# A change to a kernel

A Trainium2 kernel in raw Bass. Each change is traced through the code before it is run; then its result is given, and at the end why.

## The kernel

This version passes the check below. Parts that the changes do not touch are left out, as marked.

~~~python
from contextlib import ExitStack
import concourse.bass as bass
from concourse import mybir
F32 = mybir.dt.float32
F32R = mybir.dt.float32r
BF16 = mybir.dt.bfloat16
I32 = mybir.dt.int32
U32 = mybir.dt.uint32
ALU = mybir.AluOpType
ACT = mybir.ActivationFunctionType
AX = mybir.AxisListType
P = 128
BANK = 512
MASKED = -1e30
LN_EPS = 1e-5
class Shapes:
    def __init__(self, x, w_k, w_g, w_1):
        self.T, self.D = x.shape[1], x.shape[2]
        self.H, self.DH = w_k.shape[0], w_k.shape[1]
        self.NT = self.T // P
        self.NC = self.T // BANK
        self.TPC = BANK // P
        self.PAIRS = self.H * self.DH // P
        self.HL = 16
        self.E, self.GD = w_g.shape
        self.FCH = w_1.shape[2] // P
        self.SLOTS = -(-(self.NT + self.E - 1) // 4) * 4
def make_identity(pool, tile, done, ready):
    pool.memset(tile, 0.0).then_inc(done, 1)
    pool.wait_ge(done, 1)
    pool.affine_select(out=tile, in_=tile, compare_op=ALU.not_equal, fill=1.0, base=0,
                       pattern=[[-1, P]], channel_multiplier=1).then_inc(ready, 1)
def attention(nc, shp, keep, x_in, w_k, w_q, w_v, w_o, fetch):
# ... lines 34 to 43 stand in the diff
        return row(u) // TPC + 1
    def width(u, c):
        return min(BANK, (row(u) + 1) * P - c * BANK)
# ... lines 47 to 73 stand in the diff
        for w in range(UNITS + 1):
            ns = chunks(w) if w < UNITS else 0
            ne = chunks(w - 1) if w else 0
            opens = w % 4 == 1 and w > 4
            fill = []
            if opens:
                j = w // 4 - 1
                lens = [max(chunks(u) if u < UNITS else 0, chunks(u - 1)) for u in range(w, w + 4)]
                items = back_of(j)
                fill = [rest[:2], rest[2:3], rest[3:4], rest[4:]] if len(rest) > 2 else [rest]
                if j < STEPS - 2 and chunks(4 * (j + 2)) == NC:
                    items, rest = items[:-LATE], items[-LATE:]
# ... lines 86 to 109 stand in the diff
        def sb(name, shape, dt=F32):
            return ctx.enter_context(nc.sbuf_tensor("at_" + name, shape, dt))
        sems = []
        def sem(name):
            sems.append(nc.alloc_semaphore("at_" + name))
# ... lines 115 to 144 stand in the diff
        s_c0, s_c1, s_c2, s_const = sem("s_c0"), sem("s_c1"), sem("s_c2"), sem("s_const")
# ... lines 146 to 186 stand in the diff
                pool.memset(maskb[:, :], 0.0).then_inc(s_c2, 1)
# ... lines 188 to 194 stand in the diff
                        last = pool.tensor_copy(fix[:, :], wT[n][:, bass.ds(pair, 1), :].rearrange("d a f -> d (a f)"))
                    last.then_inc(s_wfix, 1)
                projection_weights(0)
                with pool.Fori(0, PAIRS - 1) as pair:
                    pool.wait_ge(s_proj, N_PJ * (pair + 1))
                    projection_weights(pair + 1)
            @block.vector
            def _(dve):
                dve.wait_ge(s_xin, 16)
# ... lines 204 to 206 left out
                    dve.wait_ge(s_stat, t + 1)
                    dve.bn_aggr(mv[:, t, :], stats[:, t, :]).then_inc(s_aggr, 1)
                dve.wait_ge(s_std, 1)
                dve.reciprocal(rstd[:, :], rstd[:, :]).then_inc(s_rstd, 1)
                dve.wait_ge(s_rstd, 1)
                for t in range(NT):
                    dve.tensor_scalar(xn[:, t, :], x[:, t, :], mv[:, t, 0:1], rstd[:, t:t + 1],
                                      ALU.subtract, ALU.mult).then_inc(s_xn, 1)
                def run(items, pair, made):
# ... lines 216 to 258 stand in the diff
                            dve.wait_ge(s_acc2, STEPS * pair + j + 2)
                            for t in (2 * j, 2 * j + 1):
                                last = dve.bn_stats(stats[:, t, :], x[:, t, :])
                            last.then_inc(s_stat, 1)
                            dve.wait_ge(s_stat, NT + j + 1)
# ... lines 264 to 280 stand in the diff
                with dve.Fori(0, PAIRS - 1) as pair:
                    run(order, pair, pair + 1)
                run(last_order, PAIRS - 1, PAIRS)
            @block.scalar
            def _(act):
                act.wait_ge(s_aggr, NT)
                act.activation(rstd[:, :], mv[:, :, 1], ACT.Sqrt, bias=keep["eps"][:, 0:1]).then_inc(s_std, 1)
# ... lines 288 to 337 stand in the diff
                            last.then_inc(s_hi, 1)
# ... lines 339 to 365 stand in the diff
                def free_bank(use, pair, made):
                    same = [u for u in range(len(BANKS)) if BANKS[u] == BANKS[use]]
                    before = max([u for u in same if u < use], default=None)
                    if before is None:
                        before, made = max(same), made - 1
                    if before >= V_FIRST:
                        pe.wait_ge(s_v, N_V * made + before - V_FIRST + 1)
# ... lines 373 to 436 stand in the diff
                                free_bank(N_SC + i, pair, made)
                            pe.matmul(ring[(N_SC + i) % RING][:, :], (wk_fix, wq_fix)[kind][:, :], xnT[:, c * BANK:(c + 1) * BANK],
                                      start=True, stop=True).then_inc(s_proj, 1)
                        elif it[0] == "vproject":
                            m = it[1]
                            free_bank(V_FIRST + m, pair, made)
                            bank = ring[BANKS[V_FIRST + m]]
                            wv = wT["v"][:, bass.ds(made, 1), :].rearrange("d a f -> d (a f)")
                            for b in range(TPC):
                                t = m * TPC + b
                                last = pe.matmul(bank[:, b * P:(b + 1) * P], xnT[:, t * P:(t + 1) * P], wv, start=True, stop=True)
                            last.then_inc(s_vproj, 1)
                run(opening, 0, 0, True)
                with pe.Fori(0, PAIRS - 1) as pair:
                    run(order, pair, pair + 1, False)
                run(last_order, PAIRS - 1, PAIRS, False)
        nc.clear_and_free_semaphores(sems)
        nc.all_engine_barrier()
def layernorm_steps(keep, shp, stats, mv, rstd, s_stat, s_aggr, s_std, s_rstd):
    x = keep["x"]
    def on_vector(dve):
# ... lines 458 to 463 left out
        dve.reciprocal(rstd[:, :], rstd[:, :]).then_inc(s_rstd, 1)
        dve.wait_ge(s_rstd, 1)
    def on_scalar(act):
        act.wait_ge(s_aggr, shp.NT)
        act.activation(rstd[:, :], mv[:, :, 1], ACT.Sqrt, bias=keep["eps"][:, 0:1]).then_inc(s_std, 1)
    return on_vector, on_scalar
def skewed(eng, tiles, ring, offsets, emit):
    deepest = max(offsets.values())
    head = -(-(deepest + ring) // ring) * ring
    def peeled(steps):
        for n in steps:
            for stage, off in offsets.items():
                if 0 <= n - off < tiles:
# ... lines 477 to 485 left out
def ffn(nc, shp, keep, tag, w_red, w_g, scratch_in, scratch_out, has_stats, out=None):
    T, D, NT, NC, TPC = shp.T, shp.D, shp.NT, shp.NC, shp.TPC
    E, GD, FCH, SLOTS = shp.E, shp.GD, shp.FCH, shp.SLOTS
    x, ident, wall = keep["x"], keep["ident"], keep["wall"]
# ... lines 490 to 492 left out
    with ExitStack() as ctx:
        def sb(name, shape, dt=F32):
            return ctx.enter_context(nc.sbuf_tensor(tag + name, shape, dt))
        sems = []
        def sem(name):
            sems.append(nc.alloc_semaphore(tag + name))
            return sems[-1]
        ps = [ctx.enter_context(nc.psum_tensor(f"{tag}ps{i}", [P, BANK], F32)) for i in range(8)]
        stats, rstd, mv = sb("stats", [P, NT, 6]), sb("rstd", [P, NT]), keep["mv"]
        xn, xnT = sb("xn", [P, NT, D + 1]), sb("xnT", [D, T])
# ... lines 503 to 510 left out
        over, tiles, ends, starts = sb("over", [P, E, NT]), sb("tiles", [P, E]), sb("ends", [P, E]), sb("starts", [P, E])
# ... lines 512 to 520 left out
        s_stat, s_aggr, s_std, s_rstd = sem("s_stat"), sem("s_aggr"), sem("s_std"), sem("s_rstd")
        s_gin, s_xn, s_xnTp, s_xnT = sem("s_gin"), sem("s_xn"), sem("s_xnTp"), sem("s_xnT")
        s_wg, s_wgsq, s_wgn, s_wgTp, s_wgT = sem("s_wg"), sem("s_wgsq"), sem("s_wgn"), sem("s_wgTp"), sem("s_wgT")
        s_gateP, s_gate, s_lg, s_sub, s_ex = sem("s_gateP"), sem("s_gate"), sem("s_lg"), sem("s_sub"), sem("s_ex")
        s_hot, s_rank, s_chain, s_pos, s_slot = sem("s_hot"), sem("s_rank"), sem("s_chain"), sem("s_pos"), sem("s_slot")
        s_ids, s_ready, s_scat, s_wgr, s_sum, s_out = sem("s_ids"), sem("s_ready"), sem("s_scat"), sem("s_wgr"), sem("s_sum"), sem("s_out")
        s_xs = [sem(f"s_xs{k}") for k in range(U)]
        s_xsTp, s_xsT, s_w, s_h, s_gelu, s_y, s_ys = (sem(n) for n in ("s_xsTp", "s_xsT", "s_w", "s_h", "s_gelu", "s_y", "s_ys"))
        s_store = [sem(f"s_store{k}") for k in range(U)]
        s_got = [sem(f"s_got{c}") for c in range(NC)]
# ... lines 531 to 537 left out
        with nc.Block() as block:
            @block.sync
            def _(sp):
                sp.dma_start(wred[:, :], w_red).then_inc(s_gin, 16)
                sp.dma_start(wg[:, :], w_g).then_inc(s_wg, 16)
                sp.wait_ge(s_scat, 16 * NT)
                def emit(stage, turn, c):
                    s, k = U * turn + c, c % U
                    if static_tile(turn, c) is None or c >= U:
                        sp.wait_ge(s_xsT, s - U + 1)
                    sp.dma_start(xs[k][:, :], scratch_in[bass.ds(s * P, P), :]).then_inc(s_xs[k], 16)
                skewed(sp, SLOTS, U, {"load": 0}, emit)
                for k in range(U):
                    sp.wait_ge(s_store[k], 16 * (SLOTS // U))
                by_chunk = [ap.rearrange("(c t p) d -> c p t d", p=P, t=TPC) for ap in [scratch_out[0:T, :]] + ([] if out is None else [out])]
                for c in range(NC):
                    sp.dma_start(got[:, c * TPC:(c + 1) * TPC, :], by_chunk[0][c]).then_inc(s_got[c], 16)
# ... lines 555 to 560 left out
            def _(pool):
# ... lines 562 to 576 left out
            def _(dve):
# ... lines 578 to 599 left out
                def statistics(c):
                    rows = range(c * TPC, (c + 1) * TPC)
# ... lines 602 to 608 left out
                for c in range(NC):
                    if not has_stats and c + 1 < NC:
                        statistics(c + 1)
                    rows = slice(c * TPC, (c + 1) * TPC)
# ... lines 613 to 674 left out
            def _(act):
                for c in range(NC):
                    if not has_stats:
                        act.wait_ge(s_aggr, (c + 1) * TPC)
                    rows = slice(c * TPC, (c + 1) * TPC)
# ... lines 680 to 688 left out
                def emit(stage, turn, c):
# ... lines 690 to 692 left out
                    for f in range(FCH):
                        last = act.activation(hT[k][:, f, :], ps[2 + c % 2][:, f * P:(f + 1) * P], ACT.Gelu,
                                              bias=wfix[k][:, B1.start + f:B1.start + f + 1])
# ... lines 696 to 698 left out
            def _(pe):
# ... lines 700 to 749 left out
def linear_attention(nc, shp, keep, w_qkv, b_qkv, w_out, b_out):
    D, NT = shp.D, shp.NT
# ... lines 752 to 756 left out
    x, ident = keep["x"], keep["ident"]
    with ExitStack() as ctx:
        def sb(name, shape, dt=F32):
            return ctx.enter_context(nc.sbuf_tensor("li_" + name, shape, dt))
# ... lines 761 to 763 left out
        def sem(name):
            sems.append(nc.alloc_semaphore("li_" + name))
            return sems[-1]
        sums_ps = ctx.enter_context(nc.psum_tensor("li_sums", [P, 3 * BANK], F32))
        xT_ps, z_ps, qT_ps, st_ps, y_ps = (ctx.enter_context(nc.psum_tensor("li_" + n, [P, BANK], F32))
# ... lines 769 to 779 left out
        xn, xT = pair("xn", [P, D]), pair("xT", [D, P])
# ... lines 781 to 787 left out
        s_c, s_const, s_init = sem("s_c"), sem("s_const"), sem("s_init")
        s_stat, s_aggr, s_std, s_rstd = sem("s_stat"), sem("s_aggr"), sem("s_std"), sem("s_rstd")
        s_wTp, s_wT, s_dcopy = sem("s_wTp"), sem("s_wT"), sem("s_dcopy")
        s_xn, s_xTp, s_xT, s_z, s_neg, s_ex, s_v, s_qk = (sem(n) for n in ("s_xn", "s_xTp", "s_xT", "s_z", "s_neg", "s_ex", "s_v", "s_qk"))
# ... lines 792 to 798 left out
        with nc.Block() as block:
            @block.sync
            def _(sp):
# ... lines 802 to 806 left out
            def _(pool):
# ... lines 808 to 823 left out
                def emit(stage, turn, c):
                    t, k = U * turn + c, c % U
                    if stage == "bias":
                        pool.wait_ge(s_xn, t + 1)
                        rows = x[:, bass.ds(t, 1), :].rearrange("p a d -> p (a d)")
# ... lines 829 to 844 left out
            def _(dve):
                ln_vector(dve)
                dve.wait_ge(s_const, 2 * U + 3)
                def emit(stage, turn, c):
                    t, k = U * turn + c, c % U
                    if stage == "norm":
                        rows = x[:, bass.ds(t, 1), :].rearrange("p a d -> p (a d)")
                        mean = mv[:, bass.ds(t, 1), 0:1].rearrange("p a b -> p (a b)")
                        dve.tensor_scalar(xn[k][:, :], rows, mean, rstd[:, bass.ds(t, 1)], ALU.subtract, ALU.mult).then_inc(s_xn, 1)
                    elif stage == "y":
                        dve.wait_ge(s_out, t + 1)
                        dve.wait_ge(s_xb, t + 1)
                        rows = x[:, bass.ds(t, 1), :].rearrange("p a d -> p (a d)")
# ... lines 858 to 879 left out
            def _(act):
# ... lines 881 to 908 left out
            def _(pe):
# ... lines 910 to 963 left out
def prepare(nc, shp, keep, f_w1, f_b1, f_w2, f_b2, scratch_ins):
    E, FCH, D, NT, SLOTS = shp.E, shp.FCH, shp.D, shp.NT, shp.SLOTS
# ... lines 966 to 968 left out
    with nc.Block() as block:
        @block.vector
        def _(dve):
# ... lines 972 to 978 left out
        def _(pool):
# ... lines 980 to 992 left out
    def fetch(sp):
        sp.wait_ge(s_z, 2)
        for scratch in scratch_ins:
            rows = scratch.rearrange("(s p) d -> p s d", p=P)
# ... lines 997 to 1007 left out
def bass_hybrid_layers(nc, a_x, w_k, w_q, w_v, w_o, b_wqkv, b_bqkv, b_wout, b_bout,
                       f_wred, f_wg, f_w1, f_b1, f_w2, f_b2, out):
    shp = Shapes(a_x, w_k, f_wg, f_w1)
    NT, D, E = shp.NT, shp.D, shp.E
# ... lines 1012 to 1014 left out
    with ExitStack() as ctx:
        def sb(name, shape, dt=F32):
            return ctx.enter_context(nc.sbuf_tensor(name, shape, dt))
        keep = {
            "x": sb("x", [P, NT, D]), "ident": sb("ident", [P, P]), "eps": sb("eps", [P, 1]), "zeros": sb("zeros", [P, D]),
            "wall": sb("wall", [P, E, 2 * hid + shp.FCH + D]),
            "wall_cols": (slice(0, hid), slice(hid, 2 * hid), slice(2 * hid, 2 * hid + shp.FCH),
                          slice(2 * hid + shp.FCH, 2 * hid + shp.FCH + D)),
            "restart": sb("restart", [P, E, NT]), "full": sb("full", [P, E, NT]), "prio": sb("prio", [P, NT, E]),
            "slots": sb("slots", [1, shp.SLOTS, E]), "unused": sb("unused", [P, shp.SLOTS], U32), "mv": sb("mv", [P, NT, 2]), "ones8": sb("ones8", [P, E]),
            "before": sb("before", [P, P], BF16), "all": sb("all", [P, P], BF16),
        }
        for n in ("s_z", "s_c", "s_scratch", "s_wall"):
            keep[n] = ctx.enter_context(nc.semaphore(n))
# ... lines 1029 to 1037 left out
def kernel(**inputs):
# ... lines 1039 to 1044 left out
    for name in _INS:
        a = _np.ascontiguousarray(inputs[name])
        arrays[f"in_{name}_dram"] = a
        args.append(nc.dram_tensor(f"in_{name}_dram", a.shape, _mybir.dt.from_np(a.dtype), kind="ExternalInput").ap())
    for i, (shape, dtype) in enumerate(_OUTS):
        dt = _mybir.dt.from_np(_np.dtype(dtype))
        args.append(nc.dram_tensor(f"out_{i}_dram", shape, dt, kind="ExternalOutput").ap())
# ... lines 1052 to 1055 left out
~~~

## The check

Each version is built for the chip and then run in the instruction-level simulator with its race detector on. The run must end, and the outputs must be finite and agree with the reference within bounds. A version can fail by a data race, a semaphore race, a deadlock, NaN or inf, wrong values, a read of memory that it has not written, or a refusal by the build. The simulator fills memory that was never written with NaN and refuses most reads of bytes that still belong to an earlier tile. The race detector takes semaphore waits and drains, with what follows from them, as order. Queue order serves between TensorE's matmuls and transposes, except in the row-tile case below; on another engine it does not order a compute instruction's write after an earlier compute instruction's read, whatever the distance. It also counts as data races, when nothing orders them, two engines on one PSUM bank and 32-partition quadrant, reads included; two matmuls from different row tiles of one tiling mode into one bank and quadrant; and two Pool instructions in which different Q7 cores both read or both write the same 16 partitions, the cores being counted from each operand's start partition. A wait on an engine's compute instruction covers its earlier compute instructions. Most reads of SBUF or PSUM bytes last written under another tensor's name are refused, padding included.

## Change 1, to the kernel above

~~~diff
--- before.py
+++ after.py
@@ -34,10 +34,9 @@
     T, D, DH, NT, NC, TPC, PAIRS = shp.T, shp.D, shp.DH, shp.NT, shp.NC, shp.TPC, shp.PAIRS
     x, ident = keep["x"], keep["ident"]
     SCALE = float(DH) ** -0.5
-    RING = 5
+    RING, BACK_RING = 4, 2
     STEPS = NT // 2
     UNITS = 4 * STEPS
-    SLOTS = 8
     def row(u):
         return u // 4 * 2 + u % 4 // 2
     def chunks(u):
@@ -47,27 +46,26 @@
     first_chunk = [sum(chunks(b) for b in range(u)) for u in range(UNITS + 1)]
     N_SC = first_chunk[UNITS]
     first_group = [j * (j + 1) // 2 for j in range(STEPS + 1)]
-    N_GR = first_group[STEPS]
-    N_PJ = 2 * NC
+    N_KEY = 2 * first_group[STEPS]
+    K_PART, Q_PART = 0, 1
+    PROJECT = [(Q_PART, c) for c in range(NC - 1)] + [(K_PART, c) for c in range(NC)] + [(Q_PART, NC - 1)]
+    N_PJ = len(PROJECT)
     N_V = NC
     V_FIRST = N_SC + N_PJ
     V_BANKS = [RING - 2, RING - 1] * (N_V // 2)
     BANKS = [use % RING for use in range(V_FIRST)] + V_BANKS
+    def key_group(j, h, g):
+        return 2 * (first_group[j] + g) + h
     def back_of(j):
         items = []
         for g in range(j + 1):
-            items += [("turn", j, 0, g), ("turn", j, 1, g)]
+            items += [("keys", j, 0, g), ("keys", j, 1, g)]
             if g:
                 items += [("value", j, g - 1, 0), ("value", j, g - 1, 1)]
         return items + [("value", j, j, 0), ("value", j, j, 1), ("leave", j)]
     def spread(items, weights):
         ends = [round(len(items) * sum(weights[:i]) / sum(weights)) for i in range(len(weights) + 1)]
         return [items[a:b] for a, b in zip(ends, ends[1:])]
-    def slot_weights(n, opens):
-        w = [1] * n
-        return [0] * ((n + 1) // 2) + w[(n + 1) // 2:] if opens and n > 1 else w
-    def exp_slot(c, ne):
-        return max(c - 1, 0)
     LATE = 4
     def issue_order(projections):
         order, rest = [], []
@@ -86,24 +84,26 @@
                 else:
                     rest = []
                 rest = rest + [("out", j), ("add", j)]
-                dealt = spread(items, [v for i, n in enumerate(lens) for v in slot_weights(n, i == 0)])
+                dealt = spread(items, [v for i, n in enumerate(lens)
+                                       for v in ([0] * ((n + 1) // 2) + [1] * (n // 2) if i == 0 and n > 1 else [1] * n)])
             for k in range(max(ns, ne)):
                 if k < ns:
                     order.append(("score", w, k))
-                if opens and k == 0:
-                    order.append(("sums", j))
                 order += fill.pop(0) if fill else []
                 order += dealt.pop(0) if w > 4 else []
-                order += [("exp", w - 1, c) for c in range(ne) if exp_slot(c, ne) == k]
         j = STEPS - 1
         if not projections:
-            order += [("sums", j), ("out", j - 1), ("add", j - 1)] + back_of(j) + [("out", j), ("add", j)]
+            order += [("out", j - 1), ("add", j - 1)] + back_of(j) + [("out", j), ("add", j)]
             return [it for item in order for it in ([item, ("stats", item[1])] if item[0] == "add" else [item])]
-        order += [("project", 0), ("sums", j), ("project", 1), ("out", j - 1), ("add", j - 1), ("low", 0)]
-        for i, items in enumerate(spread(back_of(j), [1] * (N_PJ - 2))):
-            order += [("project", i + 2)] + items + [("low", i + 1)]
+        order += [("project", 0), ("project", 1), ("low", 0), ("out", j - 1), ("add", j - 1), ("project", 2), ("low", 1)]
+        made = NC - 1
+        for item in back_of(j):
+            order.append(item)
+            if item[0] == "keys" and item[2] == 1 and item[3] % (TPC // 2) == TPC // 2 - 1:
+                order += [("project", made), ("low", made - 1)]
+                made += 1
         values = [("vproject", m) for m in range(N_V)]
-        return order + values[:1] + [("low", N_PJ - 1)] + values[1:2] + [("out", j), ("add", j)] + values[2:]
+        return order + [("project", made), ("low", made - 1)] + values[:1] + [("low", made)] + values[1:2] + [("out", j), ("add", j)] + values[2:]
     order, last_order = issue_order(True), issue_order(False)
     opening = [(step, i) for i in range(N_PJ) for step in ("project", "low")] + [("vproject", m) for m in range(N_V)]
     with ExitStack() as ctx:
@@ -115,30 +115,31 @@
             return sems[-1]
         ps = [ctx.enter_context(nc.psum_tensor(f"at_ps{i}", [P, BANK], F32)) for i in range(8)]
         ring = ps[:RING]
-        turn_ps = ps[RING:RING + 2]
-        z_ps = ps[RING + 2][:, 0:2 * P]
-        o_ps = [ps[RING + 2][:, 2 * D:4 * D], ps[RING + 2][:, 0:2 * D]]
+        back_ps = ps[RING:RING + BACK_RING]
+        VH = DH + 1
+        z_ps = [bank[0:VH, 0:2 * P] for bank in ps[6:8]]
+        o_ps = [[bank[:, i * (BANK // 2):i * (BANK // 2) + D + 1] for i in range(2)] for bank in ps[6:8]]
         stats = sb("stats", [P, NT, 6])
         mv = keep["mv"]
         rstd = sb("rstd", [P, NT])
+        xn = sb("xn", [P, NT, D])
         xnT = sb("xnT", [D, T])
+        wnat = {n: sb("wnat_" + n, [P, PAIRS, P]) for n in "qkv"}
+        wnat_o = sb("wnat_o", [P, PAIRS * P])
         wT = {n: sb("wT_" + n, [P, PAIRS, P]) for n in "qkv"}
-        wo_bd = sb("wo_bd", [P, PAIRS, 2, D])
+        wo1 = sb("wo1", [VH, PAIRS, 2, D + 1])
         wq_fix, wk_fix = sb("wq_fix", [D, P]), sb("wk_fix", [D, P])
         k_st = [sb(f"k_st{h}", [P, T], F32R) for h in range(2)]
-        q_parts = [sb(f"q_parts{h}", [P, 2, T], F32R) for h in range(2)]
-        q_hi, q_lo = ([q[:, i, :] for q in q_parts] for i in range(2))
-        v = sb("v", [P, NT, P])
-        prob = [[sb(f"prob{k}{i}", [P, T - P * (i < 2)]) for i in range(4)] for k in range(2)]
-        wnat = {n: prob[0][i][:, 0:PAIRS * P].rearrange("p (a f) -> p a f", f=P) for i, n in enumerate("qkv")}
-        wnat_o = prob[0][3][:, 0:PAIRS * P]
-        xn = prob[1][2][:, 0:NT * D].rearrange("p (t d) -> p t d", d=D)
+        q_hi = [sb(f"q_hi{h}", [P, T], F32R) for h in range(2)]
+        k_one = [sb(f"k_one{h}", [P, T], F32R) for h in range(2)]
+        q_max = [sb(f"q_max{h}", [P, T], F32R) for h in range(2)]
+        max_row = [DH, 0]
+        v = sb("v", [P, NT, 2, VH])
         probT = [[sb(f"probT{h}{k}", [P, BANK]) for k in range(2)] for h in range(2)]
-        zT = [sb(f"zT{k}", [P, 2 * P]) for k in range(2)]
-        cmax = sb("cmax", [P, SLOTS, NC])
-        nmax = sb("nmax", [P, SLOTS])
-        esum = sb("esum", [P, 2, 4, NC])
-        rsum, rinv = sb("rsum", [P, 2, 4]), sb("rinv", [P, 2, 4])
+        zT = [sb(f"zT{k}", [VH, 2, 2 * P]) for k in range(2)]
+        cmax = sb("cmax", [P, 4, NC])
+        nmax = sb("nmax", [P, 2, 2, 2], F32R)
+        rinv = sb("rinv", [P, 2, 2])
         identb = sb("identb", [P, P], BF16)
         maskb = sb("maskb", [P, P], BF16)
         s_xin, s_win = sem("s_xin"), [sem(f"s_win{i}") for i in range(4)]
@@ -146,41 +147,53 @@
         s_stat, s_aggr, s_std, s_rstd, s_xn = (sem(n) for n in ("s_stat", "s_aggr", "s_std", "s_rstd", "s_xn"))
         s_setT, s_setcp = sem("s_setT"), sem("s_setcp")
         s_wfix = sem("s_wfix")
-        s_dup = [sem(f"s_dup{c}") for c in range(NC)]
+        s_copies = [sem(f"s_copies{c}") for c in range(NC)]
         s_proj, s_hi, s_lo = sem("s_proj"), sem("s_hi"), sem("s_lo")
         s_vproj, s_v = sem("s_vproj"), sem("s_v")
-        s_score, s_cmax, s_nmax, s_exp = sem("s_score"), sem("s_cmax"), sem("s_nmax"), sem("s_exp")
-        s_turn = [sem(f"s_turn{h}") for h in range(2)]
-        s_probT = [sem(f"s_probT{h}") for h in range(2)]
+        s_score, s_cmax, s_nmax = sem("s_score"), sem("s_cmax"), sem("s_nmax")
+        s_max = [sem(f"s_max{k}") for k in range(2)]
+        s_keys, s_exp = sem("s_keys"), sem("s_exp")
         s_z, s_zT, s_o = sem("s_z"), sem("s_zT"), sem("s_o")
-        s_rsum, s_rinv, s_acc1, s_acc2 = sem("s_rsum"), sem("s_rinv"), sem("s_acc1"), sem("s_acc2")
-        N_SET = 4 * PAIRS // TPC + NC
+        s_rinv, s_acc1, s_acc2 = sem("s_rinv"), sem("s_acc1"), sem("s_acc2")
+        N_SET = 3 * PAIRS // TPC + 2 * PAIRS // TPC + NC
         FIRST_MANY = next(u for u in range(UNITS) if chunks(u) > 1)
-        N_CMAX = N_SC - first_chunk[FIRST_MANY]
-        FIRST_SUMS = FIRST_MANY // 4
-        N_RSUM = STEPS - FIRST_SUMS
+        N_MANY = UNITS - FIRST_MANY
         with nc.Block() as block:
             @block.sync
             def _(sp):
                 sp.dma_start(x[:, :, :], x_in[0].rearrange("(t p) d -> p t d", p=P)).then_inc(s_xin, 16)
                 for i, (n, w) in enumerate((("q", w_q), ("k", w_k), ("v", w_v))):
-                    sp.dma_start(wnat[n], w.rearrange("h f d -> (h f) d").rearrange("(a p) d -> p a d", p=P)).then_inc(s_win[i], 16)
-                sp.dma_start(wnat_o, w_o).then_inc(s_win[3], 16)
-                def second_copies(made):
-                    for c in range(NC):
-                        cols = slice(c * BANK, (c + 1) * BANK)
-                        sp.wait_ge(s_lo, N_PJ * made + NC + c + 1)
+                    sp.dma_start(wnat[n][:, :, :], w.rearrange("h f d -> (h f) d").rearrange("(a p) d -> p a d", p=P)).then_inc(s_win[i], 16)
+                sp.dma_start(wnat_o[:, :], w_o).then_inc(s_win[3], 16)
+                def second_copy(c, made):
+                    cols = slice(c * BANK, (c + 1) * BANK)
+                    sp.wait_ge(s_hi, N_PJ * made + PROJECT.index((Q_PART, c)) + 1)
+                    for h in range(2):
+                        here, there = slice(DH * h, DH * (h + 1)), slice(DH * (1 - h), DH * (2 - h))
+                        sp.dma_start(q_hi[h][there, cols].bitcast(F32), q_hi[h][here, cols].bitcast(F32)).then_inc(s_copies[c], 16)
+                def maxima(pair):
+                    for j in range(STEPS):
+                        u = 4 * j + 4
+                        if chunks(u - 1) == 1:
+                            sp.wait_ge(s_cmax, N_SC * pair + first_chunk[u])
+                        else:
+                            sp.wait_ge(s_nmax, N_MANY * pair + u - FIRST_MANY)
                         for h in range(2):
-                            here, there = slice(DH * h, DH * (h + 1)), slice(DH * (1 - h), DH * (2 - h))
-                            sp.dma_start(q_parts[h][there, :, cols].bitcast(F32), q_parts[h][here, :, cols].bitcast(F32)).then_inc(s_dup[c], 16)
-                second_copies(0)
+                            to = q_max[h][max_row[h]:max_row[h] + 1, 2 * j * P:2 * (j + 1) * P]
+                            sp.dma_start(to.bitcast(F32).rearrange("a (i p) -> p i a", p=P),
+                                         nmax[:, j % 2, h, :].bitcast(F32).unsqueeze(2),
+                                         allow_slow_non_contiguous=True).then_inc(s_max[j % 2], 16)
+                for c in range(NC):
+                    second_copy(c, 0)
                 fetch(sp)
                 with sp.Fori(0, PAIRS - 1) as pair:
-                    second_copies(pair + 1)
+                    maxima(pair)
+                    for c in range(NC):
+                        second_copy(c, pair + 1)
+                maxima(PAIRS - 1)
             @block.gpsimd
             def _(pool):
-                pool.sem_inc(s_probT[0], 1)
-                pool.sem_inc(s_probT[1], 1)
+                pool.sem_inc(s_exp, BACK_RING)
                 pool.sem_inc(s_acc2, 1)
                 make_identity(pool, ident[:, :], s_c0, s_const)
                 make_identity(pool, identb[:, :], s_c1, s_const)
@@ -188,7 +201,17 @@
                 pool.wait_ge(s_c2, 1)
                 pool.affine_select(out=maskb[:, :], in_=maskb[:, :], compare_op=ALU.is_ge, fill=MASKED, base=0,
                                    pattern=[[-1, P]], channel_multiplier=1).then_inc(s_const, 1)
-                pool.memset(wo_bd[:, :, :, :], 0.0).then_inc(s_const, 1)
+                pool.memset(wo1[DH:VH, :, :, 0:D], 0.0)
+                pool.memset(wo1[DH:VH, :, :, D:D + 1], 1.0)
+                pool.memset(wo1[0:DH, :, :, D:D + 1], 0.0)
+                pool.memset(v[:, :, :, DH:VH], 1.0)
+                for h in range(2):
+                    there = slice(DH * (1 - h), DH * (2 - h))
+                    pool.memset(q_max[h][there, :].bitcast(F32), 0.0)
+                    pool.memset(k_one[h][there, :].bitcast(F32), 0.0).then_inc(s_c2, 1)
+                    pool.wait_ge(s_c2, h + 2)
+                    last = pool.memset(k_one[h][max_row[h]:max_row[h] + 1, :].bitcast(F32), 1.0)
+                last.then_inc(s_const, 1)
                 pool.wait_ge(s_setcp, N_SET - NC)
                 def projection_weights(pair):
                     for fix, n in ((wk_fix, "k"), (wq_fix, "q")):
@@ -216,43 +239,32 @@
                     for it in items:
                         if it[0] == "score":
                             _, u, c = it
-                            k = first_chunk[u] + c
+                            j, h, i, k = u // 4, u % 2, u % 4 // 2, first_chunk[u] + c
                             bank = ring[k % RING][:, 0:width(u, c)]
+                            if j >= 2 and u % 4 == 0 and c == 0:
+                                dve.wait_ge(s_max[j % 2], 32 * (STEPS // 2 * pair + j // 2))
                             dve.wait_ge(s_score, N_SC * pair + k + 1)
                             if chunks(u) == 1:
-                                dve.tensor_reduce(nmax[:, u % SLOTS:u % SLOTS + 1], bank, AX.X, ALU.max, negate=True).then_inc(s_nmax, 1)
+                                dve.tensor_reduce(nmax[:, j % 2, h, i:i + 1], bank, AX.X, ALU.max, negate=True).then_inc(s_cmax, 1)
                                 continue
-                            dve.tensor_reduce(cmax[:, u % SLOTS, c:c + 1], bank, AX.X, ALU.max).then_inc(s_cmax, 1)
+                            dve.tensor_reduce(cmax[:, u % 4, c:c + 1], bank, AX.X, ALU.max).then_inc(s_cmax, 1)
                             if c == chunks(u) - 1:
-                                dve.wait_ge(s_cmax, N_CMAX * pair + k + 1 - first_chunk[FIRST_MANY])
-                                dve.tensor_reduce(nmax[:, u % SLOTS:u % SLOTS + 1], cmax[:, u % SLOTS, 0:c + 1], AX.X, ALU.max,
+                                dve.wait_ge(s_cmax, N_SC * pair + k + 1)
+                                dve.tensor_reduce(nmax[:, j % 2, h, i:i + 1], cmax[:, u % 4, 0:c + 1], AX.X, ALU.max,
                                                   negate=True).then_inc(s_nmax, 1)
-                        elif it[0] == "turn" and it[2] == 1:
-                            _, j, h, g = it
-                            n, w = first_group[j] + g, (4 if g < j else 3) * P
-                            dve.wait_ge(s_turn[1], N_GR * pair + n + 1)
-                            dve.tensor_copy(probT[1][n % 2][:, 0:w], turn_ps[1][:, 0:w]).then_inc(s_probT[1], 1)
-                        elif it[0] == "sums":
-                            j = it[1]
-                            n, k = chunks(4 * j), j % 2
-                            dve.wait_ge(s_exp, N_SC * pair + first_chunk[4 * j + 4])
-                            if n == 1:
-                                dve.reciprocal(rinv[:, k, :].unsqueeze(2), esum[:, k, :, 0:1]).then_inc(s_rinv, 1)
-                                continue
-                            dve.tensor_reduce(rsum[:, k, :], esum[:, k, :, 0:n], AX.X, ALU.add).then_inc(s_rsum, 1)
-                            dve.wait_ge(s_rsum, N_RSUM * pair + j + 1 - FIRST_SUMS)
-                            dve.reciprocal(rinv[:, k, :], rsum[:, k, :]).then_inc(s_rinv, 1)
                         elif it[0] == "add":
                             j = it[1]
-                            dve.wait_ge(s_rinv, STEPS * pair + j + 1)
                             dve.wait_ge(s_o, STEPS * pair + j + 1)
+                            for h in range(2):
+                                sums = ps[6 + h][:, :].rearrange("p (i c) -> p i c", i=2)[:, :, D:D + 1]
+                                dve.reciprocal(rinv[:, h, :].unsqueeze(2), sums).then_inc(s_rinv, 1)
+                            dve.wait_ge(s_rinv, 2 * (STEPS * pair + j + 1))
                             for h, done in enumerate((s_acc1, s_acc2)):
                                 if h:
                                     dve.wait_ge(s_acc1, STEPS * pair + j + 1)
                                 for i in range(2):
-                                    last = dve.scalar_tensor_tensor(x[:, 2 * j + i, :], o_ps[i][:, h * D:(h + 1) * D],
-                                                                    rinv[:, j % 2, 2 * i + h:2 * i + h + 1], x[:, 2 * j + i, :],
-                                                                    ALU.mult, ALU.add)
+                                    last = dve.scalar_tensor_tensor(x[:, 2 * j + i, :], o_ps[h][i][:, 0:D], rinv[:, h, i:i + 1],
+                                                                    x[:, 2 * j + i, :], ALU.mult, ALU.add)
                                 last.then_inc(done, 1)
                         elif it[0] == "stats":
                             j = it[1]
@@ -264,17 +276,17 @@
                             for t in (2 * j, 2 * j + 1):
                                 dve.bn_aggr(mv[:, t, :], stats[:, t, :])
                         elif it[0] == "low":
-                            kind, c = divmod(it[1], NC)
+                            kind, c = PROJECT[it[1]]
                             cols = slice(c * BANK, (c + 1) * BANK)
                             bank = ring[(N_SC + it[1]) % RING]
                             dve.wait_ge(s_hi, N_PJ * made + it[1] + 1)
                             for h in range(2):
                                 here, there = slice(DH * h, DH * (h + 1)), slice(DH * (1 - h), DH * (2 - h))
-                                if kind == 0:
+                                if kind == K_PART:
                                     last = dve.tensor_tensor(k_st[h][there, cols], bank[here, :],
                                                              k_st[h][here, cols].bitcast(F32), ALU.subtract)
                                     continue
-                                last = dve.scalar_tensor_tensor(q_lo[h][here, cols], bank[here, :], SCALE,
+                                last = dve.scalar_tensor_tensor(q_max[h][here, cols], bank[here, :], SCALE,
                                                                 q_hi[h][here, cols].bitcast(F32), ALU.mult, ALU.subtract)
                             last.then_inc(s_lo, 1)
                 run(opening, 0, 0)
@@ -288,50 +300,40 @@
                 W_GROUPS = PAIRS // TPC
                 dst = [wT[n][:, TPC * i:TPC * (i + 1), :] for n in "qkv" for i in range(W_GROUPS)]
                 dst = [d.rearrange("p a f -> p (a f)") for d in dst]
-                act.wait_ge(s_const, 4)
                 for i in range(N_SET):
                     act.wait_ge(s_setT, i + 1)
                     if i < 3 * W_GROUPS:
                         last = act.activation(dst[i], ps[i % 8][:, :], ACT.Copy)
-                    elif i < 4 * W_GROUPS:
-                        pairs = slice(TPC * (i - 3 * W_GROUPS), TPC * (i - 3 * W_GROUPS + 1))
-                        for h in range(2):
-                            rows = slice(DH * h, DH * (h + 1))
-                            last = act.activation(wo_bd[rows, pairs, h, :],
-                                                  ps[i % 8][rows, :].rearrange("p (a d) -> p a d", d=D), ACT.Copy)
+                    elif i < 5 * W_GROUPS:
+                        a = (i - 3 * W_GROUPS) * TPC // 2
+                        last = act.activation(wo1[0:DH, a:a + TPC // 2, :, 0:D],
+                                              ps[i % 8][0:DH, :].rearrange("p (a h d) -> p a h d", h=2, d=D), ACT.Copy)
                     else:
-                        c = i - 4 * W_GROUPS
+                        c = i - 5 * W_GROUPS
                         last = act.activation(xnT[:, c * BANK:(c + 1) * BANK], ps[i % 8][:, :], ACT.Copy)
                     last.then_inc(s_setcp, 1)
                 def run(items, pair, made):
                     for it in items:
-                        if it[0] == "exp":
-                            _, u, c = it
-                            j, h, k, w = u // 4, u % 2, first_chunk[u] + c, width(u, c)
-                            if c == 0:
-                                act.wait_ge(s_nmax, UNITS * pair + u + 1)
-                                if j >= 2 and u % 4 < 2:
-                                    act.wait_ge(s_turn[h], N_GR * pair + first_group[j - 1])
-                            act.activation(prob[j % 2][u % 4][:, c * BANK:c * BANK + w], ring[k % RING][:, 0:w], ACT.Exp,
-                                           bias=nmax[:, u % SLOTS:u % SLOTS + 1],
-                                           accum_out=esum[:, j % 2, u % 4, c:c + 1]).then_inc(s_exp, 1)
-                        elif it[0] == "turn" and it[2] == 0:
+                        if it[0] == "keys":
                             _, j, h, g = it
-                            n, w = first_group[j] + g, (4 if g < j else 3) * P
-                            act.wait_ge(s_turn[0], N_GR * pair + n + 1)
-                            act.activation(probT[0][n % 2][:, 0:w], turn_ps[0][:, 0:w], ACT.Copy).then_inc(s_probT[0], 1)
+                            n, w = key_group(j, h, g), (4 if g < j else 3) * P
+                            act.wait_ge(s_keys, N_KEY * pair + n + 1)
+                            act.activation(probT[h][n // 2 % 2][:, 0:w], back_ps[n % BACK_RING][:, 0:w], ACT.Exp).then_inc(s_exp, 1)
                         elif it[0] == "leave":
                             j = it[1]
                             act.wait_ge(s_z, STEPS * pair + j + 1)
-                            act.activation(zT[j % 2][:, :], z_ps, ACT.Copy).then_inc(s_zT, 1)
+                            for h in range(2):
+                                last = act.activation(zT[j % 2][:, h, :], z_ps[h], ACT.Copy)
+                            last.then_inc(s_zT, 1)
                         elif it[0] == "project":
-                            kind, c = divmod(it[1], NC)
+                            kind, c = PROJECT[it[1]]
                             cols = slice(c * BANK, (c + 1) * BANK)
                             bank = ring[(N_SC + it[1]) % RING]
                             act.wait_ge(s_proj, N_PJ * made + it[1] + 1)
                             for h in range(2):
-                                here, there = slice(DH * h, DH * (h + 1)), slice(DH * (1 - h), DH * (2 - h))
-                                if kind == 0:
+                                here = slice(DH * h, DH * (h + 1))
+                                if kind == K_PART:
+                                    act.activation(k_one[h][here, cols], bank[here, :], ACT.Copy)
                                     last = act.activation(k_st[h][here, cols], bank[here, :], ACT.Copy)
                                     continue
                                 last = act.activation(q_hi[h][here, cols], bank[here, :], ACT.Copy, scale=SCALE)
@@ -339,27 +341,27 @@
                         elif it[0] == "vproject":
                             m = it[1]
                             act.wait_ge(s_vproj, N_V * made + m + 1)
-                            act.activation(v[:, TPC * m:TPC * (m + 1), :].rearrange("p t f -> p (t f)"),
-                                           ring[BANKS[V_FIRST + m]][:, :], ACT.Copy).then_inc(s_v, 1)
-                act.activation(zT[0][:, 0:1], keep["eps"][:, 0:1], ACT.Exp)
+                            act.activation(v[:, TPC * m:TPC * (m + 1), :, 0:DH],
+                                           ring[BANKS[V_FIRST + m]][:, :].rearrange("p (t h f) -> p t h f", h=2, f=DH), ACT.Copy).then_inc(s_v, 1)
+                act.activation(zT[0][:, 0, 0:1], keep["eps"][0:VH, 0:1], ACT.Exp)
                 run(opening, 0, 0)
                 with act.Fori(0, PAIRS - 1) as pair:
                     run(order, pair, pair + 1)
                 run(last_order, PAIRS - 1, PAIRS)
             @block.tensor
             def _(pe):
-                pe.wait_ge(s_const, 3)
+                pe.wait_ge(s_const, 4)
                 src = []
                 for i, n in enumerate("qkv"):
                     src += [(s_win[i], 16, wnat[n][:, a, :]) for a in range(PAIRS)]
-                src += [(s_win[3], 16, wnat_o[:, a * P:(a + 1) * P]) for a in range(PAIRS)]
+                src += [(s_win[3], 16, wnat_o[:, a * DH:(a + 1) * DH]) for a in range(2 * PAIRS)]
                 src += [(s_xn, t + 1, xn[:, t, :]) for t in range(NT)]
                 for i, (ready, count, tile) in enumerate(src):
                     grp, k = divmod(i, TPC)
                     if k == 0 and grp >= 8:
                         pe.wait_ge(s_setcp, grp - 7)
                     pe.wait_ge(ready, count)
-                    last = pe.transpose(ps[grp % 8][:, k * P:(k + 1) * P], tile, ident[:, :])
+                    last = pe.transpose(ps[grp % 8][0:tile.shape[1], k * P:(k + 1) * P], tile, ident[:, :])
                     if k == TPC - 1:
                         last.then_inc(s_setT, 1)
                 pe.wait_ge(s_setcp, N_SET)
@@ -373,64 +375,73 @@
                     elif before >= N_SC:
                         pe.wait_ge(s_lo, N_PJ * made + before - N_SC + 1)
                     else:
-                        pe.wait_ge(s_exp, N_SC * pair + before + 1)
+                        pe.wait_ge(s_cmax, N_SC * pair + before + 1)
                 def run(items, pair, made, first):
                     for it in items:
                         if it[0] == "score":
                             _, u, c = it
                             r, h = row(u), u % 2
                             if r % TPC == 0 and u % 4 == 0:
-                                pe.wait_ge(s_lo, N_PJ * (made - 1) + r // TPC + 1)
-                                pe.wait_ge(s_dup[r // TPC], 32 * made)
+                                seen = r // TPC
+                                last_made = max(PROJECT.index((K_PART, seen)), PROJECT.index((Q_PART, seen)))
+                                pe.wait_ge(s_lo, N_PJ * (made - 1) + last_made + 1)
+                                pe.wait_ge(s_copies[seen], 32 * made)
                             k, w = first_chunk[u] + c, width(u, c)
                             free_bank(k, pair, made)
                             bank = ring[k % RING]
-                            keys = k_st[h][:, c * BANK:c * BANK + w]
-                            pe.matmul(bank[:, 0:w], q_hi[h][:, r * P:(r + 1) * P], keys, start=True, stop=False)
-                            if c == chunks(u) - 1:
-                                pe.matmul(bank[:, w - P:w], identb[:, :], maskb[:, :], start=False, stop=False)
-                            last = pe.matmul(bank[:, 0:w], q_lo[h][:, r * P:(r + 1) * P], keys, start=False, stop=True)
+                            diagonal = c == chunks(u) - 1
+                            last = pe.matmul(bank[:, 0:w], q_hi[h][:, r * P:(r + 1) * P], k_st[h][:, c * BANK:c * BANK + w],
+                                             start=True, stop=not diagonal)
+                            if diagonal:
+                                last = pe.matmul(bank[:, w - P:w], identb[:, :], maskb[:, :], start=False, stop=True)
                             last.then_inc(s_score, 1)
-                        elif it[0] == "turn":
+                        elif it[0] == "keys":
                             _, j, h, g = it
-                            n = first_group[j] + g
-                            if g == 0:
-                                pe.wait_ge(s_exp, N_SC * pair + first_chunk[4 * j + 3 + h])
-                            pe.wait_ge(s_probT[h], N_GR * pair + n + 1)
-                            tiles = [(t, i) for t in (2 * g, 2 * g + 1) for i in range(2) if t <= 2 * j + i]
-                            for b, (t, i) in enumerate(tiles):
-                                last = pe.transpose(turn_ps[h][:, b * P:(b + 1) * P],
-                                                    prob[j % 2][2 * i + h][:, t * P:(t + 1) * P], ident[:, :])
-                            last.then_inc(s_turn[h], 1)
+                            n = key_group(j, h, g)
+                            if g == 0 and h == 0:
+                                pe.wait_ge(s_max[j % 2], 32 * (STEPS // 2 * pair + j // 2 + 1))
+                            pe.wait_ge(s_exp, N_KEY * pair + n + 1)
+                            bank = back_ps[n % BACK_RING]
+                            for b in range(2):
+                                t = 2 * g + b
+                                keys = slice(t * P, (t + 1) * P)
+                                skip = max(t - 2 * j, 0)
+                                queries = slice((2 * j + skip) * P, (2 * j + 2) * P)
+                                at, w = 2 * P * b, (2 - skip) * P
+                                pe.matmul(bank[:, at:at + w], k_st[h][:, keys], q_hi[h][:, queries], start=True, stop=False)
+                                if t >= 2 * j:
+                                    pe.matmul(bank[:, at:at + P], maskb[:, :], identb[:, :], start=False, stop=False)
+                                last = pe.matmul(bank[:, at:at + w], k_one[h][:, keys], q_max[h][:, queries], start=False, stop=True)
+                            last.then_inc(s_keys, 1)
                         elif it[0] == "value":
                             _, j, g, b = it
-                            n, t = first_group[j] + g, 2 * g + b
+                            t = 2 * g + b
                             if b == 0:
                                 if j == 0:
                                     pe.wait_ge(s_v, N_V * made)
                                 if g == 0:
                                     pe.wait_ge(s_acc2, STEPS * pair + j + 1)
-                                for h in range(2):
-                                    pe.wait_ge(s_probT[h], N_GR * pair + n + 2)
+                                pe.wait_ge(s_exp, N_KEY * pair + key_group(j, 1, g) + 1 + BACK_RING)
                             last_tile = t == 2 * j + 1
                             to, w = (P, P) if last_tile else (0, 2 * P)
                             for h in range(2):
-                                rows = slice(DH * h, DH * (h + 1))
-                                last = pe.matmul(z_ps[rows, to:to + w], v[:, t, rows], probT[h][n % 2][:, 2 * P * b:2 * P * b + w],
+                                last = pe.matmul(z_ps[h][:, to:to + w], v[:, t, h, :],
+                                                 probT[h][key_group(j, h, g) // 2 % 2][:, 2 * P * b:2 * P * b + w],
                                                  start=t == 0, stop=last_tile)
                             if last_tile:
                                 last.then_inc(s_z, 1)
                         elif it[0] == "out":
                             j = it[1]
                             pe.wait_ge(s_zT, STEPS * pair + j + 1)
-                            for i in range(2):
-                                last = pe.matmul(o_ps[i], zT[j % 2][:, i * P:(i + 1) * P],
-                                                 wo_bd[:, bass.ds(pair, 1), :, :].rearrange("f a h d -> f (a h d)"),
-                                                 start=True, stop=True)
+                            for h in range(2):
+                                for i in range(2):
+                                    last = pe.matmul(o_ps[h][i], zT[j % 2][:, h, i * P:(i + 1) * P],
+                                                     wo1[:, bass.ds(pair, 1), h, :].rearrange("f a d -> f (a d)"),
+                                                     start=True, stop=True)
                             last.then_inc(s_o, 1)
                         elif it[0] == "project":
                             i = it[1]
-                            kind, c = divmod(i, NC)
+                            kind, c = PROJECT[i]
                             if i == 0:
                                 pe.wait_ge(s_wfix, made + 1)
                             if not first or i >= RING:
~~~

### Trace

1. Hunks in order.
   - Constants: `RING` 5 to 4, `BACK_RING` 2, `PROJECT`, `N_KEY`; the turn, exp and sums items become keys.
   - `issue_order`: dealing of items, and projections inside `back_of(STEPS-1)`.
   - Buffers: ring in ps0-3, `back_ps` in 4-5, `z_ps`/`o_ps` in 6-7. New `wo1`, `k_one`, `q_max`, `xn`, `wnat`, 65-wide `v`; `prob` goes.
   - Semaphores: `s_copies`, `s_max`, `s_keys`; `s_exp` re-used.
   - sync: `second_copy`, `maxima`.
   - gpsimd: partial-partition memsets on `wo1`, `q_max`, `k_one`, and a memset on `v`.
   - vector: maxima, reciprocal from PSUM. scalar: Exp of keys. tensor: transposed scores, `value`, `out`.

2. Sizes. The deciding inputs are not printed; T=2048 and DH=64 serve as a trial: NT=16, NC=4, STEPS=8, UNITS=32, N_SC=80, N_PJ=8, N_KEY=72. `prob` frees 63,488 bytes per partition; `k_one` and `q_max` add 32,768, `q_parts` shrinks by 16,384, and `xn` and `wnat` add moderate amounts. Space shrinks.

3. Do projections overwrite keys still in use? `PROJECT` is Q0,Q1,Q2,K0..K3,Q3. In `back_of(7)`, K0 is projected after keys g=1, which finishes key tiles 0-3; K3 after g=7; Q3 after all. ACT waits `s_proj` and DVE waits `s_hi`, so both follow the PE reads. `low` runs 0, 1, then 2-5 in the loop, then 6 and 7: each once. Project i waits for low i-4, always issued before it. `vproject` 0 takes bank 2 after low 6, and `vproject` 1 bank 3 after low 7. Closed.

4. Keys and banks. `s_exp` starts at 2. Keys n waits n+1: n=0 waits 1, n=2 waits 3, which is exp 0; n=71 waits 72, exp 69. The single pool increment precedes any ACT increment, because keys 0 needs it. `value` waits n+3, which is exp n complete. `probT` group G overwrites G-2, whose `value` items precede keys G on the PE. Late items are refilled before the dealt keys at the opening unit, where weights are 0,0,1,1. Closed.

5. Values. Rows of `k_st` hold high and low K against the copied `q_hi`; `k_one` multiplies K high by `q_max` low, plus a one against the negated maximum at row 64 (h=0) or row 0 (h=1). The mask product `maskb` by `identb` gives `maskb[q,k]`, the transpose needed. For t=2j+1 the block sits at 256 with width 128, giving the 384 columns that Exp reads. The ones column of `v` makes row 64 of z the sum, and `wo1[64, ..., D]=1` carries it to column D. Closed.

6. Maxima. SP waits `s_cmax` at `first_chunk[u]` for one-chunk units, otherwise `s_nmax` at u-FIRST_MANY; both count exactly. `s_max[j%2]` receives 32 per j; DVE waits for j-2 before rewriting `nmax`, so no two rounds share the semaphore in flight. At j=0 of the next pair, DVE has passed `add` 7, which follows the PE wait on `s_max`. Is `cmax[:, u%4]` rewritten over an unordered read by the reduction of u-4? The `s_cmax` wait for u-3 covers that earlier DVE instruction. Closed.

7. `o_ps` and `rinv`. `out` waits `s_zT`; DVE waits `s_o`; the next `value` waits `s_acc2` at STEPS*pair+j+1, so banks 6 and 7 are handed on. `rinv` is rewritten only after `s_o`, which follows `s_acc2`. ACT's lost `s_const` wait is replaced by the PE wait of 4 before `s_setT`. Closed.

8. The DMA destination `to...rearrange("a (i p) -> p i a", p=P)` puts a free step in the leading dim and the single partition last, count 1. The Trainium skill warns about later dims that step partitions; a count of one takes no such step. A plain transposed form can be refused by the compiler, so a doubt remains, not a finding.

9. Pool neighbours. `affine_select(out=maskb[:, :]...)` covers partitions 0-127 from start 0: core 4 writes 64-79. With no wait after it comes `pool.memset(wo1[DH:VH, :, :, 0:D], 0.0)`, start partition 64, so counted from its own start core 0 writes in 64-79. Then `pool.memset(v[:, :, :, DH:VH], 1.0)` starts at 0: core 4 again on 64-79. Then `pool.memset(q_max[h][there, :]...)` for h=0 starts at 64: cores 0-3 write 64-127, which `v` gave to cores 4-7. Is there a wait between them? The first is `pool.wait_ge(s_c2, h + 2)`, after the `k_one[0]` memset. So these writes are unordered.

10. Does that matter when the bytes differ? The GPSIMD page of the Trainium skill says consecutive Pool instructions are no barrier between Q7 cores. The check counts two Pool instructions in which different cores write the same 16 partitions as a data race and names no byte overlap; its read-with-read case could not be about bytes. The old `pool.memset(wo_bd[:, :, :, :], 0.0)` started at partition 0, so the cores agreed.

11. Weighing. Synchronisation among the other engines closes, and the arithmetic agrees. The Pool memsets starting at partition 64 stand unordered beside full-height writes, on every schedule and at the start of the run. The remaining doubt is whether the rule also demands shared bytes; the transposed DMA is the lesser risk. The forecast is a data race among the Pool memsets.

Verdict before the run: it fails with a data race (chance of passing: 42 in 100).

### Result

The version was refused by the build.

~~~text
AssertionError: Cannot rearrange SBTensorHandle or PSumTensorHandle across different partitions
  line 1041, in bass_hybrid_layers: attention(nc, shp, keep, a_x, w_k, w_q, w_v, w_o, fetch)
  line 162, in attention: @block.sync
  line 190, in _: maxima(pair)
  line 183, in maxima: sp.dma_start(to.bitcast(F32).rearrange("a (i p) -> p i a", p=P),
~~~

## Trying a fix

Line 183 of the message is the destination in `maxima`, called at line 190. `to` is one partition of `q_max[h]` with 2*P columns. `"a (i p) -> p i a"` puts a step along that row in the leading dim and the partition last; an SBUF access takes its partition from the leading dim, so the rearrange is refused. Step 8 left this as a doubt. The change set it off when it moved the maxima from a per-partition bias into a row. A repair has to turn [P, 2] per head into [1, 2*P] while both SBUF sides keep their partition dim first. DRAM allows any order, so a DRAM tensor takes the scattered store and each row loads back after a wait. No other printed rearrange moves an SBUF partition dim.

~~~diff
--- before.py
+++ after.py
@@ -154,4 +154,6 @@
         s_max = [sem(f"s_max{k}") for k in range(2)]
         s_keys, s_exp = sem("s_keys"), sem("s_exp")
+        s_turned = sem("s_turned")
+        turned = nc.dram_tensor("at_turned", [2, 2, 2 * P], F32).ap()
         s_z, s_zT, s_o = sem("s_z"), sem("s_zT"), sem("s_o")
         s_rinv, s_acc1, s_acc2 = sem("s_rinv"), sem("s_acc1"), sem("s_acc2")
@@ -179,9 +181,11 @@
                         else:
                             sp.wait_ge(s_nmax, N_MANY * pair + u - FIRST_MANY)
+                        sp.dma_start(turned[j % 2].rearrange("h (i p) -> p h i", p=P),
+                                     nmax[:, j % 2, :, :].bitcast(F32),
+                                     allow_slow_non_contiguous=True).then_inc(s_turned, 16)
+                        sp.wait_ge(s_turned, 16 * (STEPS * pair + j + 1))
                         for h in range(2):
                             to = q_max[h][max_row[h]:max_row[h] + 1, 2 * j * P:2 * (j + 1) * P]
-                            sp.dma_start(to.bitcast(F32).rearrange("a (i p) -> p i a", p=P),
-                                         nmax[:, j % 2, h, :].bitcast(F32).unsqueeze(2),
-                                         allow_slow_non_contiguous=True).then_inc(s_max[j % 2], 16)
+                            sp.dma_start(to.bitcast(F32), turned[j % 2, h:h + 1, :]).then_inc(s_max[j % 2], 16)
                 for c in range(NC):
                     second_copy(c, 0)
~~~

Both SBUF sides now keep the partition first, and only the DRAM side is reordered. `s_turned` gains 16 per step with one store in flight; `s_max` still gains 32. A DRAM slot is rewritten only after the waits that already guard `nmax`. New risks are the default kind of the DRAM tensor and the strided store. The refusal came before any run, so the Pool memsets of step 9 may still be reported; that weighs most. Chance of passing: 40 in 100.

The patched version failed with a data race.

~~~text
RaceCondition: Serialization hazard (Pool instruction with Q7 core 4 writing SBUF partitions 64-79 then Pool instruction with Q7 core 0 writing SBUF partitions 64-79): the earlier instruction is Pool instruction #18 and engine Pool is only synchronized with Pool instructions through #17 when the current instruction issues; two Q7 cores both reading, or both writing, the same 16 SBUF partitions at the same time can corrupt data and hang the Pool engine (seen on trn2 hardware). Make the Pool engine wait for the earlier instruction's completion before it issues the current one.
Earlier instruction:
I-297 :  PL TensorScalarAffineSelect out=[dt.bfloat16@at_maskb_set:[[128, 128], [1, 128]]] in=[R[Pool_val_-246811958_298], dt.bfloat16@at_maskb_set:[[128, 128], [1, 128]]] base=0 pattern=[[-1, 128]] channel_multiplier=1 compare_op=AluOpType.is_ge fill_value=nan  update:S[at_s_const]++1
[cut]
~~~

### A second try, on top of the first

The run shows the first cause was right: the build accepts `maxima`, and a fault that the refusal hid now shows, the one of step 9. The message names the `affine_select` on `maskb`, in which core 4 writes partitions 64-79, and then core 0 writing them; the later instruction is cut. By the code it is the change's `pool.memset(wo1[DH:VH, :, :, 0:D], 0.0)`, whose cores count from partition 64. The same slip follows twice: `v` from partition 0 after the `wo1` rows, and `q_max[0]` from 64 after `v`. Moving `v` up beside `maskb` leaves one passage from full-height writes to starts at 64, and one wait there covers both earlier instructions. Later memsets agree on their cores wherever they share partitions, up to the waits in the loop.

~~~diff
--- before.py
+++ after.py
@@ -206,13 +206,14 @@
                 pool.affine_select(out=maskb[:, :], in_=maskb[:, :], compare_op=ALU.is_ge, fill=MASKED, base=0,
                                    pattern=[[-1, P]], channel_multiplier=1).then_inc(s_const, 1)
+                pool.memset(v[:, :, :, DH:VH], 1.0).then_inc(s_c2, 1)
+                pool.wait_ge(s_c2, 2)
                 pool.memset(wo1[DH:VH, :, :, 0:D], 0.0)
                 pool.memset(wo1[DH:VH, :, :, D:D + 1], 1.0)
                 pool.memset(wo1[0:DH, :, :, D:D + 1], 0.0)
-                pool.memset(v[:, :, :, DH:VH], 1.0)
                 for h in range(2):
                     there = slice(DH * (1 - h), DH * (2 - h))
                     pool.memset(q_max[h][there, :].bitcast(F32), 0.0)
                     pool.memset(k_one[h][there, :].bitcast(F32), 0.0).then_inc(s_c2, 1)
-                    pool.wait_ge(s_c2, h + 2)
+                    pool.wait_ge(s_c2, h + 3)
                     last = pool.memset(k_one[h][max_row[h]:max_row[h] + 1, :].bitcast(F32), 1.0)
                 last.then_inc(s_const, 1)
~~~

`s_c2` now counts `maskb`, `v`, then each `k_one`: 1, 2, 3, 4, matching the waits 1, 2 and h + 3. After the wait at 2, partitions 64-79 are touched by core 0 only, until the wait for the second `k_one` covers them before the full-height copies. `s_const` still reaches 4. What remains is a fault elsewhere that this early stop hid, in the DRAM detour or the new score path; the trace found those orders closed. Chance of passing: 66 in 100.

The patched version passed the check.

The run confirms both patches together under the check; the patched version was not run on a chip. It cures both faults. SP gives up issuing the loads until each store has landed, and `turned` adds a DRAM tensor and a trip through it. One correction to the last forecast: it says of "the DRAM detour or the new score path" that "the trace found those orders closed", but the trace predates the detour and could not cover it.

## Why change 1 failed

The rule is in the builder's message, and a length of 1 does not exempt the partition dim from it. Before the change the maxima stayed one value per partition, used as the bias of the Exp, so no DMA had to turn them.

The run of the first patch brought out a second fault, with a rule of its own. In a Pool instruction the Q7 cores are counted from the operand's start partition, and two instructions in which different cores write the same 16 partitions need a wait between them, whichever bytes they write. Pool's queue order does not serve as that wait. Before the change `wo_bd` was filled from partition 0, like its neighbours, so each core kept to its own partitions.

On a chip. The build refuses this version, so no program exists and nothing reaches a chip.

The trace in hindsight. Step 8 quoted the faulty call, saw that a free step leads and the partition comes last, and still left "a doubt remains, not a finding". It mentioned that a plain transposed form can be refused, but tested only whether a later dim steps partitions. The test it missed is the other half: dim 0 of an SBUF operand has to be the partition dim. The SBUF page of the Trainium skill says that a compute engine takes its partitions from dim 0 alone, and the DMA page says the same of the DGE. A refusal by the build also comes before any race, so step 11 ranked the two places in the wrong order.

Steps 9 and 10 named a real fault, which the first run could not reach. The run of the first patch settles the doubt of step 11: `maskb`, which the message names, and `wo1`, which by the code the cut later instruction writes, are different tensors, and the race is reported all the same, so the rule asks for no shared bytes.

To carry over. When a change adds a `rearrange` to an SBUF or PSUM slice, check that the partition dim is still dim 0 of the result, even when it has length 1, and rank a refusal by the build ahead of any race. Keep the race on the list, because the refusal hides it: Pool instructions that start at different partitions need a wait where different cores both write, or both read, the same 16 partitions.
